# A change to a kernel

A Trainium2 kernel in Tile. Each change is traced through the code before it is run; then its result is given, and at the end why.

## The kernel

This version passes the check below.

~~~python
from contextlib import ExitStack
import concourse.bass as bass
import concourse.tile as tile
from concourse import mybir
from concourse.masks import make_identity
from concourse._compat import with_exitstack
F32 = mybir.dt.float32
I32 = mybir.dt.int32
AF = mybir.ActivationFunctionType
ALU = mybir.AluOpType
AX = mybir.AxisListType
PE = mybir.EngineType.PE
P = 128
B, D, L = 8, 256, 512
NH = 8
H = D // NH
NT = 16
R = D // NT
NTOK = NT * P
NLB = L // P
NCHUNK = 4
TPC = NT // NCHUNK
TC = TPC * P
NEXP = 8
FF = 352
F_TILES = [(0, 128), (128, 128), (256, 96)]
SFF = 2 * FF
NSF = 6
LAST = SFF % P
NGU = 2 * NLB * FF
NWD = len(F_TILES) * L
NBLK = 2 * NTOK // P + NEXP - 1
CPE = NTOK // P
NSURE = NBLK - 3
Q = 32
NQ = P // Q
EPS = 1e-5
WARM = 6
SCALE = 2.5
@with_exitstack
def tile_xattn_moe(
    ctx: ExitStack,
    tc: tile.TileContext,
    x: bass.AP,
    cT: bass.AP,
    toep: bass.AP,
    skip: bass.AP,
    gwT: bass.AP,
    sgu: bass.AP,
    sd: bass.AP,
    egu: bass.AP,
    ed: bass.AP,
    out: bass.AP,
):
    nc = tc.nc
    V, G, A, T, S = nc.vector, nc.gpsimd, nc.scalar, nc.tensor, nc.sync
    ctx.enter_context(tc.manual_schedule())
    PS = bass.MemoryType.PSUM
    def pool(name, bufs=1, stack=ctx, **kw):
        return stack.enter_context(tc.tile_pool(name=name, bufs=bufs, **kw))
    shared_scope, conv_scope, ps_scope = ExitStack(), ExitStack(), ExitStack()
    const = pool("const")
    small = pool("small", 2)
    dram = pool("dram", space=bass.MemoryType.DRAM)
    rows = pool("rows", 4)
    shp = pool("shp", stack=shared_scope)
    cvp = pool("cvp", 3, stack=conv_scope, side="right")
    ps_cv = pool("ps_cv", 3, stack=ps_scope, space=PS)
    ps_gu = pool("ps_gu", 3, stack=ps_scope, space=PS)
    ps_tp = pool("ps_tp", 2, stack=ps_scope, space=PS)
    x1, x2, ctxT, tzs = {}, {}, {}, {}
    def load_tile(t):
        if t < NT:
            x1[t] = cvp.tile([P, L], F32, tag="x1", name=f"x1_{t}")
            S.dma_start(out=x1[t], in_=x[t])
            ctxT[t] = cvp.tile([P, NLB, B, R], F32, tag="ctx", name=f"ctxT_{t}", bufs=6)
            S.dma_start(out=ctxT[t], in_=cT[t])
    def load_residual(t):
        if t < NT:
            x2[t] = shp.tile([P, L], F32, tag="x2", name=f"x2_{t}", bufs=10)
            S.dma_start(out=x2[t], in_=x[t])
    def load_toeplitz(h):
        if h < H:
            tzs[h] = cvp.tile([P, L], F32, tag="tz", name=f"tz_{h}", bufs=4)
            S.dma_start(out=tzs[h], in_=toep[h])
    load_tile(0)
    load_toeplitz(0)
    load_tile(1)
    load_toeplitz(1)
    ones = const.tile([P, P], F32, name="ones")
    G.memset(ones, 1.0)
    filler = rows.tile([P, 2 * P], F32, tag="xg", name="filler")
    G.memset(filler, 0.0)
    ident = const.tile([P, P], F32, name="ident")
    make_identity(nc, ident)
    skip_sb = const.tile([P, D], F32, name="skip_sb")
    S.dma_start(out=skip_sb, in_=skip.partition_broadcast(P))
    gw_sb = const.tile([P, NLB, 32], F32, name="gw_sb")
    G.memset(gw_sb, 0.0)
    S.dma_start(out=gw_sb[:, :, :NEXP], in_=gwT.rearrange("(k p) e -> p k e", p=P))
    load_tile(2)
    load_toeplitz(2)
    rank = const.tile([P, NEXP], F32, name="rank")
    base = const.tile([P, NEXP], F32, name="base")
    for e in range(NEXP):
        G.memset(rank[:, e : e + 1], float(NEXP - e))
        G.memset(base[:, e : e + 1], float(NTOK * e))
    upper = const.tile([P, P], F32, name="upper")
    G.memset(upper, 1.0)
    G.affine_select(
        out=upper,
        in_=upper,
        pattern=[[1, P]],
        compare_op=ALU.is_gt,
        fill=0.0,
        base=0,
        channel_multiplier=-1,
    )
    def iota(name, n, step, mult, base=0, dtype=F32):
        t = const.tile([P, n], dtype, name=name)
        G.iota(
            t,
            pattern=[[step, n]],
            base=base,
            channel_multiplier=mult,
            allow_small_or_imprecise_dtypes=True,
        )
        return t
    tokoff = iota("tokoff", NT, P, 1, base=-NTOK)
    lane = iota("lane", 1, 0, 1)
    blockno = iota("blockno", NBLK, 1, 0)
    thresh = iota("thresh", CPE, P, 0)
    quarter = const.tile([P, 1], F32, name="quarter")
    for q in range(NQ):
        G.memset(quarter[q * Q : (q + 1) * Q], float(q))
    place = const.tile([P, NEXP], F32, name="place")
    G.tensor_copy(place, base)
    xn_d = dram.tile([NTOK + P, L], F32, name="xn_d")
    xv_d = [dram.tile([P, L], F32, name=f"xv_d{t}") for t in range(NT)]
    NCOL = NEXP * CPE
    table = dram.tile([P * NCOL, 2], F32, name="table")
    zero = rows.tile([P, L], F32, tag="xg", name="zero")
    G.memset(zero, 0.0)
    S.dma_start(out=table.rearrange("(p c) f -> p (c f)", p=P), in_=zero[:, : 2 * NCOL])
    S.dma_start(out=xn_d[NTOK:, :], in_=zero)
    S.dma_start(out=out[NTOK:, :], in_=zero)
    wsh = shp.tile([P, NLB, 2 * SFF], F32, name="wsh")
    wshd = shp.tile([P, NSF, L], F32, name="wshd")
    def load_shared():
        S.dma_start(out=wsh, in_=sgu)
        S.dma_start(
            out=wshd[:, : NSF - 1], in_=sd[: (NSF - 1) * P].rearrange("(t p) d -> p t d", p=P)
        )
        for half in range(2):
            S.dma_start(
                out=wshd[half * LAST : (half + 1) * LAST, NSF - 1], in_=sd[(NSF - 1) * P :]
            )
    def stats(mv, n, src):
        st = small.tile([P, V.BN_STATS_DIM], F32, tag="st", name=f"st{n}")
        V.bn_stats(st, src)
        V.bn_aggr(mv, st)
    def rstd_of(mvs, n, m):
        r = small.tile([P, m], F32, tag="rstd", name=f"rstd{n}")
        V.tensor_scalar_add(r, mvs[:, :m, 1], EPS)
        A.activation(r, r, AF.Sqrt)
        V.reciprocal(r, r)
        nb = small.tile([P, 2], F32, tag="nb", name=f"nb{n}")
        V.scalar_tensor_tensor(nb[:, :m], mvs[:, :m, 0], -1.0, r, ALU.mult, ALU.mult)
        return [(r[:, i : i + 1], nb[:, i : i + 1]) for i in range(m)]
    def normed(xn, src, rb):
        A.activation(xn, src, AF.Identity, scale=rb[0], bias=rb[1])
    def transposed(dst, src, n):
        pt = ps_tp.tile([P, NLB, P], F32, tag="tp", name=f"pt{n}")
        for k in range(NLB):
            T.transpose(pt[:, k, :], src[:, k * P : (k + 1) * P], ident)
        A.copy(dst, pt)
    vT, convT, xfT, xn1, xn2 = {}, {}, {}, {}, {}
    def make_vT(t):
        vT[t] = cvp.tile([P, NLB, B, R], F32, tag="vT", name=f"vT_{t}")
        transposed(vT[t].rearrange("p k b r -> p k (b r)"), xn1.pop(t), f"v_{t}")
    xq = {}
    def quarters(key, rows_d):
        xq[key] = cvp.tile([P, NQ, P], F32, tag="xq", name=f"xq_{key[0]}{key[1]}", bufs=3)
        for q in range(NQ):
            S.dma_start(
                out=xq[key][q * Q : (q + 1) * Q],
                in_=rows_d[:, q * P : (q + 1) * P].rearrange("(c b) m -> b c m", b=Q),
            )
    def squares_T(dst, key):
        V.transpose(
            dst.rearrange("p k (c b) -> p c k b", b=Q),
            xq.pop(key).rearrange("p c (k a) -> p c k a", a=Q),
        )
    def first_norm(t, rb):
        xn = cvp.tile([P, NQ, NLB, Q], F32, tag="xn1", name=f"xn1_{t}", bufs=2)
        normed(xn, x1.pop(t).rearrange("p (k s a) -> p s k a", s=NQ, a=Q), rb)
        A.dma_start(out=xv_d[t], in_=xn.rearrange("p s k a -> p (s k a)"))
    def square_vT(t):
        vT[t] = cvp.tile([P, NLB, B, R], F32, tag="vT", name=f"vT_{t}")
        squares_T(vT[t].rearrange("p k b r -> p k (b r)"), ("v", t))
    def second_norm(t, rb):
        xn = cvp.tile([P, L], F32, tag="xn2", name=f"xn2_{t}", bufs=2)
        normed(xn, x2[t], rb)
        A.dma_start(out=xn_d[t * P : (t + 1) * P, :], in_=xn)
        if t < NT - 1:
            return
        xn2[t] = cvp.tile([P, NLB, NQ, Q], F32, tag="xn1", name="xn2_kqa", bufs=2)
        A.copy(xn2[t], xn.rearrange("p (q k a) -> p k q a", q=NQ, a=Q))
    def xfT_of(t):
        c, i = divmod(t, TPC)
        if i == 0:
            xfT[c] = shp.tile([P, NLB, TPC, P], F32, tag="xfT", name=f"xfT_{c}", bufs=2)
        return xfT[c][:, :, i, :]
    def square_xfT(t):
        squares_T(xfT_of(t), ("f", t))
    def make_xfT(t):
        transposed(xfT_of(t), xn2.pop(t).rearrange("p k q a -> p (k q a)"), f"f_{t}")
    kvs = {}
    def head_cols(h):
        t, hh = divmod(h, 2)
        return t, slice(hh * NH, (hh + 1) * NH)
    def make_kv(h):
        if h >= H:
            return
        t, cols = head_cols(h)
        kv = cvp.tile([P, NLB, B, NH, NH], F32, tag="kv", name=f"kv_{h}")
        for mb in range(NLB):
            G.tensor_tensor(
                kv[:, mb],
                vT[t][:, mb, :, cols].unsqueeze(2).to_broadcast([P, B, NH, NH]),
                ctxT[t][:, mb, :, cols].unsqueeze(3).to_broadcast([P, B, NH, NH]),
                ALU.mult,
            )
        kvs[h] = kv
    def conv_products(h):
        kv, tz = kvs.pop(h), tzs.pop(h)
        pss = []
        for lb in range(NLB):
            ps = ps_cv.tile([P, B, NH, NH], F32, tag="cv", name=f"cv_{h}_{lb}")
            for mb in range(lb + 1):
                T.matmul(
                    ps.rearrange("p b j i -> p (b j i)"),
                    lhsT=tz[:, (lb - mb) * P : (lb - mb + 1) * P],
                    rhs=kv[:, mb].rearrange("p b j i -> p (b j i)"),
                    start=(mb == 0),
                    stop=(mb == lb),
                )
            yield ps
    def weigh(h, lb, ps):
        t, cols = head_cols(h)
        if h % 2 == 0 and lb == 0:
            convT[t] = cvp.tile([P, NLB, B, R], F32, tag="conv", name=f"convT_{t}")
        prod = cvp.tile([P, B, NH, NH], F32, tag="prod", name=f"prod_{h}_{lb}", bufs=2)
        V.tensor_tensor(
            prod,
            ps,
            ctxT[t][:, lb, :, cols].unsqueeze(2).to_broadcast([P, B, NH, NH]),
            ALU.mult,
        )
        V.tensor_reduce(convT[t][:, lb, :, cols], prod, AX.X, ALU.add)
    skips, sums = {}, {}
    BY_HEAD = "p k b (h i) -> p (k b h) i"
    def skip_products(t):
        if t >= NT:
            return
        s = cvp.tile([P, NLB, B, R], F32, tag="skip", name=f"skip_{t}")
        G.tensor_tensor(s, vT[t], ctxT[t], ALU.mult)
        flat = s.rearrange("p k b r -> p (k b) r")
        G.tensor_tensor(
            flat,
            flat,
            skip_sb[:, t * R : (t + 1) * R].unsqueeze(1).to_broadcast([P, NLB * B, R]),
            ALU.mult,
        )
        skips[t] = s
    def skip_sum(t):
        if t >= NT:
            return
        sums[t] = small.tile([P, NLB * B * 2], F32, tag="w", name=f"w_{t}")
        V.tensor_reduce(sums[t], skips[t].rearrange(BY_HEAD, i=NH), AX.X, ALU.add)
    def skip_spread(t):
        if t >= NT:
            return
        G.tensor_tensor(
            skips[t].rearrange(BY_HEAD, i=NH),
            ctxT[t].rearrange(BY_HEAD, i=NH),
            sums.pop(t).unsqueeze(2).to_broadcast([P, NLB * B * 2, NH]),
            ALU.mult,
        )
    def add_skip(t):
        V.tensor_tensor(convT[t], convT[t], skips.pop(t), ALU.add)
    res = {}
    def residual_T(t):
        pt = ps_tp.tile([P, NLB, P], F32, tag="tp", name=f"ptr_{t}")
        for k in range(NLB):
            T.transpose(pt[:, k, :], convT[t][:, k].rearrange("p b r -> p (b r)"), ident)
        res[t] = pt
    def add_residual(t):
        V.tensor_tensor(x2[t], x2[t], res.pop(t).rearrange("p k l -> p (k l)"), ALU.add)
    lg, plT, picks = {}, {}, {}
    scatters = []
    def route_logits(c):
        pl = ps_tp.tile([P, TC], F32, tag="tp", name=f"pl_{c}")
        for k in range(NLB):
            T.matmul(
                pl[32 * k : 32 * (k + 1)],
                lhsT=gw_sb[:, k, :],
                rhs=xfT[c][:, k].rearrange("p i t -> p (i t)"),
                start=True,
                stop=True,
            )
        lg[c] = small.tile([P, TC], F32, tag="lg", name=f"lg_{c}")
        A.copy(lg[c], pl)
    def route_T(c):
        plT[c] = ps_tp.tile([P, TPC, P], F32, tag="tp", name=f"plT_{c}")
        for i in range(TPC):
            T.transpose(plT[c][:, i, :], lg[c][:, i * P : (i + 1) * P], ident)
    shape = [P, TPC, NEXP]
    def along(t):
        return t.unsqueeze(2).to_broadcast(shape)
    def route_pick(c):
        def rt(name, s=shape, dtype=F32):
            return small.tile(s, dtype, tag=name, name=f"{name}_{c}")
        logit = rt("logit")
        V.tensor_reduce(
            logit,
            plT.pop(c).rearrange("p i (k e) -> p i e k", k=NLB)[:, :, :NEXP, :],
            AX.X,
            ALU.add,
        )
        score = rt("score")
        A.activation(score, logit, AF.Sigmoid)
        left, key, best = rt("left"), rt("key"), rt("best", [P, TPC])
        top, sel = [], []
        for n in range(2):
            src = left if n else score
            top.append(rt(f"top{n}", [P, TPC]))
            sel.append(rt(f"sel{n}"))
            V.tensor_reduce(top[n], src, AX.X, ALU.max)
            V.tensor_tensor(key, src, along(top[n]), ALU.is_equal)
            V.tensor_tensor(key, key, rank.unsqueeze(1).to_broadcast(shape), ALU.mult)
            V.tensor_reduce(best, key, AX.X, ALU.max)
            V.tensor_tensor(sel[n], key, along(best), ALU.is_equal)
            if n == 0:
                V.scalar_tensor_tensor(left, sel[0], -2.0, score, ALU.mult, ALU.add)
        den = rt("den", [P, TPC])
        V.tensor_tensor(den, top[0], top[1], ALU.add)
        V.tensor_scalar_add(den, den, 1e-20)
        V.reciprocal(den, den)
        V.tensor_scalar_mul(den, den, SCALE)
        entry = rt("entry", [P, TPC, 2, 2])
        for n in range(2):
            V.tensor_copy(entry[:, :, n, 0], tokoff[:, c * TPC : (c + 1) * TPC])
            V.tensor_tensor(entry[:, :, n, 1], top[n], den, ALU.mult)
        mask = rt("mask", [P, TPC + 1, NEXP])
        V.memset(mask[:, TPC], 0.0)
        V.tensor_tensor(mask[:, :TPC], sel[0], sel[1], ALU.add)
        before = rt("before", [P, TPC + 1, NEXP])
        V.memset(before[:, 0], 0.0)
        for i in range(TPC):
            V.tensor_tensor(before[:, i + 1], before[:, i], mask[:, i], ALU.add)
        picks[c] = (sel, entry, mask, before)
    ranks = {}
    def route_ranks(c):
        _, _, mask, before = picks[c]
        ps = ps_tp.tile([P, TPC + 1, NEXP], F32, tag="tp", name=f"rk_{c}")
        T.matmul(
            ps.rearrange("p i e -> p (i e)"),
            lhsT=ones,
            rhs=before.rearrange("p i e -> p (i e)"),
            start=True,
            stop=False,
        )
        T.matmul(
            ps.rearrange("p i e -> p (i e)"),
            lhsT=upper,
            rhs=mask.rearrange("p i e -> p (i e)"),
            start=False,
            stop=True,
        )
        ranks[c] = ps
    def route_places(c):
        def rt(name, s=shape, dtype=F32):
            return small.tile(s, dtype, tag=name, name=f"{name}_{c}")
        sel, entry, _, _ = picks.pop(c)
        ps = ranks.pop(c)
        pos = rt("pos")
        V.tensor_tensor(
            pos, ps[:, :TPC], place.unsqueeze(1).to_broadcast(shape), ALU.add
        )
        V.tensor_tensor(place, place, ps[:, TPC], ALU.add)
        for n in range(2):
            at, to = rt("at"), rt(f"to{n}", [P, TPC], I32)
            V.tensor_tensor(at, pos, sel[n], ALU.mult)
            with nc.allow_low_precision(reason="whole numbers below 2**14"):
                V.tensor_reduce(to, at, AX.X, ALU.add)
            for i in range(TPC):
                ins = G.indirect_dma_start(
                    out=table,
                    out_offset=bass.IndirectOffsetOnAxis(ap=to[:, i : i + 1], axis=0),
                    in_=entry[:, i, n, :],
                    in_offset=None,
                    bounds_check=P * NCOL - 1,
                    oob_is_err=True,
                )
                tc.declare_no_dep(ins.ins, group="table", reason="no two rows have one place")
                tc.add_to_no_dep_group("table", ins.ins)
                scatters.append(ins)
    hTs = {}
    owed = []
    def up_step(c, ft):
        if ft == 0:
            hTs[c] = shp.tile([P, NSF, TC], F32, tag="hT", name=f"hT_{c}")
        rhs = [xfT[c][:, k].rearrange("p i t -> p (i t)") for k in range(NLB)]
        def product(n, m0, m):
            if n and c == NCHUNK - 1:
                ps = ps_cv.tile([P, TC], F32, tag="cv", name=f"gu{n}_{c}_{ft}")
            else:
                ps = ps_gu.tile([P, TC], F32, tag="gu", name=f"gu{n}_{c}_{ft}")
            for k in range(NLB):
                T.matmul(
                    ps, lhsT=wsh[:, k, m0 : m0 + m], rhs=rhs[k], start=(k == 0), stop=(k == NLB - 1)
                )
            return ps
        if ft < NSF - 1:
            w = P
            g = product(0, ft * 2 * P, P)
            u = product(1, ft * 2 * P + P, P)
        else:
            w = LAST
            g = product(0, ft * 2 * P, 2 * w)
            u = g[w:]
        sg = shp.tile([P, TC], F32, tag="sg", name=f"sg_{c}_{ft}", bufs=2)
        A.activation(sg[:w], g[:w], AF.Sigmoid)
        def rest():
            V.tensor_tensor(sg[:w], sg[:w], g[:w], ALU.mult)
            if ft < NSF - 1:
                V.tensor_tensor(hTs[c][:, ft, :], sg, u, ALU.mult)
                return
            for half in range(2):
                V.tensor_tensor(
                    by_half(hTs[c][half * w : (half + 1) * w, ft], half),
                    by_half(sg[:w], half),
                    by_half(u, half),
                    ALU.mult,
                )
        owed.append(rest)
    def by_half(a, half):
        return a.rearrange("p (i h t) -> p i h t", h=2, t=P)[:, :, half]
    pair = []
    def down_step(c, i):
        t = c * TPC + i
        if i % 2 == 0:
            ps = ps_gu.tile([P, L], F32, tag="gu", name=f"dn_{t}")
        else:
            ps = ps_tp.tile([P, L], F32, tag="tp", name=f"dn_{t}")
        for ft in range(NSF - 1):
            T.matmul(
                ps,
                lhsT=hTs[c][:, ft, i * P : (i + 1) * P],
                rhs=wshd[:, ft, :],
                start=(ft == 0),
                stop=False,
            )
        pair.append((t, ps))
        if i % 2 == 0:
            return
        for half, (tt, pp) in enumerate(pair):
            at = slice(half * LAST, (half + 1) * LAST)
            j = tt - c * TPC
            T.matmul(
                pp,
                lhsT=hTs[c][at, NSF - 1, j * P : (j + 1) * P],
                rhs=wshd[at, NSF - 1, :],
                start=False,
                stop=True,
            )
        ready = pair[:]
        pair.clear()
        def rest():
            for tt, pp in ready:
                V.tensor_tensor(x2[tt], pp, x2[tt], ALU.add)
                S.dma_start(out=out[tt * P : (tt + 1) * P, :], in_=x2[tt])
        owed.append(rest)
    steps = []
    for c in range(NCHUNK):
        steps += [(8 * c + 10, up_step, c, ft) for ft in range(NSF)]
        steps += [(8 * c + 10, down_step, c, i) for i in range(TPC)]
    def settle():
        while owed:
            owed.pop(0)()
    def block_experts():
        def g(name, s, dtype=F32):
            return const.tile(s, dtype, name=name)
        V.tensor_tensor(place, place, base, ALU.subtract)
        full = g("full", [P, NEXP, CPE])
        V.tensor_tensor(
            full,
            place.unsqueeze(2).to_broadcast([P, NEXP, CPE]),
            thresh.unsqueeze(1).to_broadcast([P, NEXP, CPE]),
            ALU.is_gt,
        )
        nblk = g("nblk", [P, NEXP])
        V.tensor_reduce(nblk, full, AX.X, ALU.add)
        V.tensor_scalar_max(nblk, nblk, 1.0)
        ends = g("ends", [P, NEXP])
        V.tensor_copy(ends[:, 0:1], nblk[:, 0:1])
        for e in range(1, NEXP):
            V.tensor_tensor(ends[:, e : e + 1], ends[:, e - 1 : e], nblk[:, e : e + 1], ALU.add)
        gap = g("gap", [P, NEXP])
        V.tensor_scalar(gap, nblk, -1.0, float(CPE), ALU.mult, ALU.add)
        full_k = [P, NBLK, NEXP - 1]
        past = g("past", full_k)
        V.tensor_tensor(
            past,
            blockno.unsqueeze(2).to_broadcast(full_k),
            ends[:, : NEXP - 1].unsqueeze(1).to_broadcast(full_k),
            ALU.is_ge,
        )
        ek = g("ek", [P, NBLK], I32)
        with nc.allow_low_precision(reason="whole numbers below 8"):
            V.tensor_reduce(ek, past, AX.X, ALU.add)
        V.tensor_tensor(
            past, past, gap[:, : NEXP - 1].unsqueeze(1).to_broadcast(full_k), ALU.mult
        )
        col = g("col", [P, NBLK])
        V.tensor_reduce(col, past, AX.X, ALU.add)
        V.tensor_tensor(col, col, blockno, ALU.add)
        pick = g("pick", [P, NBLK])
        V.tensor_scalar(pick, col, lane, None, ALU.is_equal)
        used = g("used", [P, 1], I32)
        V.tensor_copy(used, ends[:, NEXP - 1 :])
        return ek, pick, used
    def load_table():
        tab = const.tile([P, P, 2], F32, name="tab")
        ins = S.dma_start(
            out=tab.rearrange("p b f -> p (b f)"),
            in_=table.rearrange("(p b) f -> p (b f)", b=P),
        )
        for s in scatters:
            tc.add_manual_dep(
                ins.ins,
                s.ins.name,
                mybir.DependencyInfo(mybir.DependencyClass.Sync, mybir.DependencyReason.DATA),
                reason="the table's rows come from all of them",
            )
        return tab
    def slots(tab, pick):
        def g(name, s, dtype=F32):
            return const.tile(s, dtype, name=name)
        by_quarter = g("by_quarter", [P, NQ, NQ, Q])
        V.tensor_copy(
            by_quarter,
            tab[:, :, 0]
            .rearrange("p (c b) -> p c b", b=Q)
            .unsqueeze(2)
            .to_broadcast([P, NQ, NQ, Q]),
        )
        ps = ps_tp.tile([P, 2 + NQ, NBLK], F32, tag="tp", name="slots_ps")
        for f in range(2):
            T.matmul(ps[:, f, :], lhsT=tab[:, :, f], rhs=pick, start=True, stop=True)
        for c in range(NQ):
            T.matmul(
                ps[:, 2 + c, :],
                lhsT=by_quarter[:, c].rearrange("p q b -> p (q b)"),
                rhs=pick,
                start=True,
                stop=True,
            )
        spare = g("spare", [P, NBLK])
        V.tensor_scalar(spare, ps[:, 0, :], 0.0, lane, ALU.is_equal, ALU.mult)
        row = g("row", [P, NBLK], I32)
        V.scalar_tensor_tensor(row, ps[:, 0, :], float(NTOK), spare, ALU.add, ALU.add)
        gate = g("gate", [P, NBLK])
        V.tensor_copy(gate, ps[:, 1, :])
        src = g("src", [P, NQ, NBLK], I32)
        for c in range(NQ):
            V.tensor_scalar_add(spare, ps[:, 2 + c, :], float(NTOK))
            V.tensor_scalar(src[:, c], spare, float(NQ), quarter, ALU.mult, ALU.add)
        return src, row, gate
    def first_norms(ts):
        mv = small.tile([P, 2, V.BN_AGGR_DIM], F32, tag="mv", name=f"mvp_{ts[0]}")
        for n, t in enumerate(ts):
            stats(mv[:, n, :], f"p_{t}", x1[t])
        r = rstd_of(mv, f"p_{ts[0]}", len(ts))
        for n, t in enumerate(ts):
            xn1[t] = cvp.tile([P, L], F32, tag="xn1", name=f"xn1_{t}", bufs=2)
            normed(xn1[t], x1.pop(t), r[n])
    first_norms([0])
    warm = ps_gu.tile([P, 2 * P], F32, tag="gu", name="warm")
    for _ in range(WARM):
        T.matmul(warm, lhsT=ones, rhs=filler, start=True, stop=True)
    make_vT(0)
    make_kv(0)
    first_norms([1])
    skip_products(0)
    make_kv(1)
    todo = iter(steps)
    done = 0
    def step():
        nonlocal done
        _, f, *a = next(todo)
        f(*a)
        done += 1
    for h in range(H):
        t, odd = divmod(h, 2)
        load_toeplitz(h + 3)
        if not odd:
            load_tile(t + 3)
            load_residual(t)
        if h == 3:
            load_shared()
        settle()
        pss = list(conv_products(h))
        weigh(h, 0, pss[0])
        ns, rs = [], None
        if odd:
            mvs = small.tile([P, 2, V.BN_AGGR_DIM], F32, tag="mv", name=f"mv_{h}")
            if t > 0:
                add_residual(t - 1)
                stats(mvs[:, len(ns), :], f"2_{t}", x2[t - 1])
                ns.append(("xn2", t - 1))
            if t + 2 < NT:
                stats(mvs[:, len(ns), :], f"1_{t}", x1[t + 2])
                ns.append(("xn1", t + 2))
            rs = rstd_of(mvs, f"_{h}", len(ns))
        else:
            if t > 0:
                add_skip(t - 1)
        weigh(h, 1, pss[1])
        if not odd and t > 0:
            if t + 1 < NT:
                square_vT(t + 1)
            if t > 1:
                square_xfT(t - 2)
        for (tag, tt), rb in sorted(zip(ns, rs or ()), key=lambda n: n[0]):
            (second_norm if tag == "xn2" else first_norm)(tt, rb)
        for tag, tt in sorted(ns):
            if tag == "xn1":
                quarters(("v", tt), xv_d[tt])
            else:
                quarters(("f", tt), xn_d[tt * P : (tt + 1) * P, :])
        c, r = divmod(h - 10, 8)
        if c >= 0:
            if r == 2:
                route_pick(c)
            if r == 4:
                route_places(c)
        weigh(h, 2, pss[2])
        if odd or h == 0:
            skip_sum(t + odd)
        weigh(h, 3, pss[3])
        if h == 0:
            make_vT(1)
        if not odd:
            skip_spread(t)
        make_kv(h + 2)
        if not odd:
            skip_products(t + 1)
        while done < min((h - 9) * 5 // 4, len(steps)) and steps[done][0] <= h:
            step()
        if not odd and t > 0:
            residual_T(t - 1)
        if c >= 0:
            if r == 0:
                route_logits(c)
            if r == 1:
                route_T(c)
            if r == 3:
                route_ranks(c)
    last_t, last_c = NT - 1, NCHUNK - 1
    settle()
    add_skip(last_t)
    square_xfT(last_t - 1)
    step()
    residual_T(last_t)
    settle()
    add_residual(last_t)
    mvs = small.tile([P, 2, V.BN_AGGR_DIM], F32, tag="mv", name="mv_last")
    stats(mvs[:, 0, :], "2_last", x2[last_t])
    second_norm(last_t, rstd_of(mvs, "_last", 1)[0])
    step()
    make_xfT(last_t)
    conv_scope.close()
    wgu_pool = pool("wgu", side="right", reuse_waits="tile")
    wgu_sb = wgu_pool.tile([P, NEXP, NGU], F32, name="wgu_sb")
    for e in range(NEXP):
        S.dma_start(out=wgu_sb[:, e], in_=egu[e])
    step()
    assert done == len(steps) - NSF - TPC
    route_logits(last_c)
    settle()
    step()
    route_T(last_c)
    route_pick(last_c)
    settle()
    step()
    route_ranks(last_c)
    route_places(last_c)
    ek, pick, used = block_experts()
    tab = load_table()
    settle()
    for _ in range(3):
        step()
        settle()
    src, row, gate = slots(tab, pick)
    step()
    settle()
    xn_q = xn_d.rearrange("t (q l) -> (t q) l", q=NQ)
    xgs, xTs, eks = {}, {}, {}
    def gather(k):
        if k >= NBLK:
            return
        xgs[k] = rows.tile([P, NQ, P], F32, tag="xg", name=f"xg_{k}")
        for c in range(NQ):
            G.indirect_dma_start(
                out=xgs[k][:, c, :],
                out_offset=None,
                in_=xn_q,
                in_offset=bass.IndirectOffsetOnAxis(ap=src[:, c, k : k + 1], axis=0),
                bounds_check=(NTOK + P) * NQ - 1,
                oob_is_err=True,
            )
    def load_ek(k):
        if k < NBLK:
            eks[k] = nc.values_load(
                ek[0:1, k : k + 1], engines=[PE], min_val=0, max_val=min(k, NEXP - 1),
                skip_runtime_bounds_check_because="a block's expert is a count of at most seven",
            )
    def block_T(k):
        if k >= NBLK:
            return
        xTs[k] = rows.tile([P, NLB, NQ, Q], F32, tag="xT", name=f"xT_{k}", bufs=3)
        V.transpose(
            xTs[k].rearrange("p k c b -> p c k b"),
            xgs.pop(k).rearrange("p c (k a) -> p c k a", a=Q),
        )
    AHEAD = 2
    for k in range(AHEAD + 2):
        gather(k)
    for k in range(AHEAD):
        load_ek(k)
    for k in range(TPC):
        step()
        settle()
        if k <= AHEAD:
            block_T(k)
    ps_scope.close()
    shared_scope.close()
    wd_pool = pool("wd", reuse_waits="tile")
    wd_sb = wd_pool.tile([P, NEXP, NWD], F32, name="wd_sb")
    for e in range(NEXP):
        wde = wd_sb[:, e].rearrange("p (t d) -> p t d", d=L)
        S.dma_start(
            out=wde[:, 0:2, :], in_=ed[e, 0 : 2 * P].rearrange("(t p) d -> p t d", p=P)
        )
        S.dma_start(out=wde[: FF - 2 * P, 2, :], in_=ed[e, 2 * P : FF])
    blk = pool("blk", 3, reuse_waits="tile")
    ps_b = pool("ps_b", 2, space=PS, reuse_waits="tile")
    NF = len(F_TILES)
    hs, hTb = {}, {}
    def block_up(k, last):
        n = min(k + 1, NEXP)
        ps = ps_b.tile([P, 2, L], F32, tag="up", name=f"up_{k}")
        wk = wgu_sb[:, :n].rearrange("p e f -> p (e f)")
        for m in range(2):
            for j in range(NLB):
                T.matmul(
                    ps[:, m, :FF],
                    lhsT=xTs[k][:, j].rearrange("p c b -> p (c b)"),
                    rhs=wk[:, bass.ds(eks[k] * NGU + (m * NLB + j) * FF, FF)],
                    start=(j == 0),
                    stop=(j == NLB - 1),
                )
        hk = blk.tile([P, FF], F32, tag="h", name=f"h_{k}")
        A.activation(hk, ps[:, 0, :FF], AF.Sigmoid)
        V.tensor_tensor(hk, hk, ps[:, 0, :FF], ALU.mult)
        xTs.pop(k)
        if not last:
            V.tensor_tensor(hk, hk, ps[:, 1, :FF], ALU.mult)
            hs[k] = hk
            return
        hp = blk.tile([P, NF, NQ, Q], F32, tag="hp", name=f"hp_{k}", bufs=1)
        for q0, q1, n in ((0, NQ - 1, NF), (NQ - 1, NQ, NF - 1)):
            squares = slice(q0 * NF * Q, (q0 * NF + (q1 - q0) * n) * Q)
            V.tensor_tensor(
                hp[:, :n, q0:q1].rearrange("p t q a -> p q t a"),
                hk[:, squares].rearrange("p (q t a) -> p q t a", t=n, a=Q),
                ps[:, 1, squares].rearrange("p (q t a) -> p q t a", t=n, a=Q),
                ALU.mult,
            )
        hs[k] = hp
    def last_hT(k):
        hp = hs.pop(k).rearrange("p t q a -> p (t q a)")
        pt = ps_b.tile([P, NF, P], F32, tag="dn", name=f"hT_ps_{k}")
        hT = blk.tile([P, NF, NQ, Q], F32, tag="hT", name=f"hTb_{k}")
        for ft, (f0, fw) in enumerate(F_TILES):
            T.transpose(pt[:fw, ft], hp[:, f0 : f0 + fw], ident)
        A.copy(hT[:, : NF - 1].rearrange("p t c b -> p t (c b)"), pt[:, : NF - 1])
        V.tensor_copy(hT[:fw, NF - 1].rearrange("p c b -> p (c b)"), pt[:fw, NF - 1])
        hTb[k] = hT
    def block_hT(k):
        hk = hs.pop(k)
        hT = blk.tile([P, NF, NQ, Q], F32, tag="hT", name=f"hTb_{k}")
        for c in range(NQ):
            for q in range(NQ):
                n = min(NF, FF // Q - q * NF)
                V.transpose(
                    hT[q * Q : (q + 1) * Q, :n, c],
                    hk[c * Q : (c + 1) * Q, q * NF * Q : (q * NF + n) * Q].rearrange(
                        "p (t a) -> p t a", a=Q
                    ),
                )
        hTb[k] = hT
    def block_down(k):
        n = min(k + 1, NEXP)
        ps = ps_b.tile([P, L], F32, tag="dn", name=f"y_{k}")
        wk = wd_sb[:, :n].rearrange("p e f -> p (e f)")
        hT = hTb.pop(k)
        for ft, (_, fw) in enumerate(F_TILES):
            T.matmul(
                ps,
                lhsT=hT[:fw, ft].rearrange("p c b -> p (c b)"),
                rhs=wk[:fw, bass.ds(eks[k] * NWD + ft * L, L)],
                start=(ft == 0),
                stop=(ft == NF - 1),
            )
        y = blk.tile([P, L], F32, tag="y", name=f"ys_{k}", bufs=3)
        A.activation(y, ps, AF.Copy, scale=gate[:, k : k + 1])
        G.indirect_dma_start(
            out=out,
            out_offset=bass.IndirectOffsetOnAxis(ap=row[:, k : k + 1], axis=0),
            in_=y,
            in_offset=None,
            bounds_check=NTOK + P - 1,
            oob_is_err=True,
            compute_op=ALU.add,
        )
    def blocks(first, end):
        for k in range(first, end):
            if k + AHEAD < end:
                load_ek(k + AHEAD)
                if k > first:
                    block_T(k + AHEAD)
            if k + AHEAD + 2 < end:
                gather(k + AHEAD + 2)
            if k < end - 1:
                block_up(k, False)
                block_hT(k)
                if k - 2 >= first:
                    block_down(k - 2)
            else:
                block_down(k - 2)
                block_up(k, True)
                block_down(k - 1)
                last_hT(k)
                block_down(k)
    more = nc.values_load(
        used[0:1, 0:1], min_val=NEXP, max_val=NBLK,
        skip_runtime_bounds_check_because="the rows fill at most so many blocks",
    )
    blocks(0, NSURE)
    with tc.If(more > NSURE):
        for k in range(NSURE, NBLK):
            gather(k)
        for k in range(NSURE, NBLK):
            block_T(k)
            if k < NSURE + AHEAD:
                load_ek(k)
        blocks(NSURE, NBLK)
def _laid_out(a):
    import numpy as np
    def by_quarter(w):
        return w.reshape(NQ, NLB, Q, -1).transpose(1, 0, 2, 3).reshape(L, -1)
    toep = np.zeros((H, P, L), np.float32)
    for p in range(P):
        toep[:, p, p:] = a["L0_xattn_k"][:, : L - p]
    x = a["x"].reshape(B, NT, R, L).transpose(1, 0, 2, 3).reshape(NT, P, L)
    c = a["ctx_2048"].reshape(B, NT, R, NLB, P)
    g, u = a["L0_ffn_shared_wg"].T, a["L0_ffn_shared_wu"].T
    cols = [w[:, f : f + P] for f in range(0, SFF, P) for w in (g, u)]
    sgu = np.concatenate(cols, axis=1)
    sgu = by_quarter(sgu).reshape(NLB, P, 2 * SFF).transpose(1, 0, 2)
    gu = np.stack([a["L0_ffn_exp_wg"], a["L0_ffn_exp_wu"]], axis=1)
    gu = gu.reshape(NEXP, 2, FF, NQ, NLB, Q).transpose(0, 3, 5, 1, 4, 2)
    nf = len(F_TILES)
    squares = [q * nf + t for t in range(nf) for q in range(NQ) if q * nf + t < FF // Q]
    order = [s * Q + a for s in squares for a in range(Q)]
    return {
        "x": x,
        "cT": c.transpose(1, 4, 3, 0, 2),
        "toep": toep,
        "skip": a["fside_S2_0"],
        "gwT": by_quarter(a["L0_ffn_gate_w"].T),
        "sgu": sgu,
        "sd": a["L0_ffn_shared_wd"].T,
        "egu": gu.reshape(NEXP, P, NGU),
        "ed": a["L0_ffn_exp_wd"].transpose(0, 2, 1)[:, order],
    }
def kernel(**inputs):
    import numpy as _np
    import concourse.bacc as _bacc
    from concourse.bass_utils import run_bass_kernel_spmd as _run
    given = _laid_out({n: _np.asarray(v) for n, v in inputs.items()})
    nc = _bacc.Bacc("TRN2", target_bir_lowering=False, num_devices=1)
    arrays, args = {}, []
    for name, a in given.items():
        a = _np.ascontiguousarray(a)
        arrays[f"in_{name}_dram"] = a
        args.append(
            nc.dram_tensor(
                f"in_{name}_dram", a.shape, mybir.dt.from_np(a.dtype), kind="ExternalInput"
            ).ap()
        )
    args.append(nc.dram_tensor("out_0_dram", (NTOK + P, L), F32, kind="ExternalOutput").ap())
    with tile.TileContext(nc) as tc:
        tile_xattn_moe(tc, *args)
    r = _run(nc, [arrays], core_ids=[0])
    o = r.results[0]["out_0_dram"][:NTOK].reshape(NT, B, R, L)
    return _np.ascontiguousarray(o.transpose(1, 0, 2, 3)).reshape(B, D, L)
~~~

## The check

Each version is built for the chip and then run in the instruction-level simulator with its race detector on. The run must end, and the outputs must be finite and agree with the reference within bounds. A version can fail by a data race, a semaphore race, a deadlock, NaN or inf, wrong values, a read of memory that it has not written, or a refusal by the build. The simulator fills memory that was never written with NaN and refuses most reads of bytes that still belong to an earlier tile. Tile gives a tile its slot at its first write; tiles of one tag take their slots in the order in which the code first writes them, while other ready work may be reordered; a deadlock over slots is found when the kernel is built.

## Change 1, to the kernel above

~~~diff
--- before.py
+++ after.py
@@ -34,7 +34,16 @@
 NSURE = NBLK - 3
 Q = 32
 NQ = P // Q
+HP = P // 2
+SIN, SOUT = (0, 1, 0, 1), (0, 1, 1, 0)
+BIN = (2, 3, 0, 1)
+STRAIGHT, TURNED = (6, 7, 2, 3, 2, 5, 4), (4, 5, 3, 2)
+TZ = [(d, d - 1) for d in STRAIGHT] + [(d - 1, d) for d in TURNED] + [(1, 0), (0, 1)]
+NTZ = len(TZ) * HP
+TZ_AT = {(0, 3): 0, (2, 3): 2, (0, 1): 3, (0, 2): 5, (1, 3): 7, (1, 2): 9}
+TZ_10, TZ_01 = 11, 12
 EPS = 1e-5
+CTXBUFS, TZBUFS = 5, 3
 WARM = 6
 SCALE = 2.5
 @with_exitstack
@@ -42,6 +51,7 @@
     ctx: ExitStack,
     tc: tile.TileContext,
     x: bass.AP,
+    xv: bass.AP,
     cT: bass.AP,
     toep: bass.AP,
     skip: bass.AP,
@@ -65,23 +75,22 @@
     rows = pool("rows", 4)
     shp = pool("shp", stack=shared_scope)
     cvp = pool("cvp", 3, stack=conv_scope, side="right")
-    ps_cv = pool("ps_cv", 3, stack=ps_scope, space=PS)
-    ps_gu = pool("ps_gu", 3, stack=ps_scope, space=PS)
+    ps_acc = pool("ps_acc", 6, stack=ps_scope, space=PS)
     ps_tp = pool("ps_tp", 2, stack=ps_scope, space=PS)
     x1, x2, ctxT, tzs = {}, {}, {}, {}
     def load_tile(t):
         if t < NT:
             x1[t] = cvp.tile([P, L], F32, tag="x1", name=f"x1_{t}")
-            S.dma_start(out=x1[t], in_=x[t])
-            ctxT[t] = cvp.tile([P, NLB, B, R], F32, tag="ctx", name=f"ctxT_{t}", bufs=6)
+            S.dma_start(out=x1[t], in_=xv[t])
+            ctxT[t] = cvp.tile([P, NLB + 2, B, R], F32, tag="ctx", name=f"ctxT_{t}", bufs=CTXBUFS)
             S.dma_start(out=ctxT[t], in_=cT[t])
     def load_residual(t):
-        if t < NT:
-            x2[t] = shp.tile([P, L], F32, tag="x2", name=f"x2_{t}", bufs=10)
+        if 0 <= t < NT:
+            x2[t] = shp.tile([P, L], F32, tag="x2", name=f"x2_{t}", bufs=9)
             S.dma_start(out=x2[t], in_=x[t])
     def load_toeplitz(h):
         if h < H:
-            tzs[h] = cvp.tile([P, L], F32, tag="tz", name=f"tz_{h}", bufs=4)
+            tzs[h] = cvp.tile([P, NTZ], F32, tag="tz", name=f"tz_{h}", bufs=TZBUFS)
             S.dma_start(out=tzs[h], in_=toep[h])
     load_tile(0)
     load_toeplitz(0)
@@ -99,7 +108,6 @@
     G.memset(gw_sb, 0.0)
     S.dma_start(out=gw_sb[:, :, :NEXP], in_=gwT.rearrange("(k p) e -> p k e", p=P))
     load_tile(2)
-    load_toeplitz(2)
     rank = const.tile([P, NEXP], F32, name="rank")
     base = const.tile([P, NEXP], F32, name="base")
     for e in range(NEXP):
@@ -225,27 +233,51 @@
         t, cols = head_cols(h)
         kv = cvp.tile([P, NLB, B, NH, NH], F32, tag="kv", name=f"kv_{h}")
         for mb in range(NLB):
+            at = BIN.index(mb)
             G.tensor_tensor(
                 kv[:, mb],
-                vT[t][:, mb, :, cols].unsqueeze(2).to_broadcast([P, B, NH, NH]),
-                ctxT[t][:, mb, :, cols].unsqueeze(3).to_broadcast([P, B, NH, NH]),
+                vT[t][:, at, :, cols].unsqueeze(2).to_broadcast([P, B, NH, NH]),
+                ctxT[t][:, at, :, cols].unsqueeze(3).to_broadcast([P, B, NH, NH]),
                 ALU.mult,
             )
         kvs[h] = kv
     def conv_products(h):
-        kv, tz = kvs.pop(h), tzs.pop(h)
-        pss = []
-        for lb in range(NLB):
-            ps = ps_cv.tile([P, B, NH, NH], F32, tag="cv", name=f"cv_{h}_{lb}")
-            for mb in range(lb + 1):
-                T.matmul(
-                    ps.rearrange("p b j i -> p (b j i)"),
-                    lhsT=tz[:, (lb - mb) * P : (lb - mb + 1) * P],
-                    rhs=kv[:, mb].rearrange("p b j i -> p (b j i)"),
-                    start=(mb == 0),
-                    stop=(mb == lb),
-                )
-            yield ps
+        kv, tz = kvs.pop(h).rearrange("p k b j i -> p k (b j i)"), tzs.pop(h)
+        pss = [
+            ps_acc.tile([P, B, NH, NH], F32, tag="acc", name=f"cv_{h}_{lb}") for lb in range(NLB)
+        ]
+        banks = [ps.rearrange("p b j i -> p (b j i)") for ps in pss]
+        half = slice(0, HP), slice(HP, P)
+        whole = slice(0, P)
+        left = [[lb + 1] * 2 for lb in range(NLB)]
+        def product(lb, mb, at, rows, cols):
+            here = [n for n in range(2) if cols.start <= n * HP < cols.stop]
+            first = left[lb][here[0]] == lb + 1
+            for n in here:
+                left[lb][n] -= 1
+            T.matmul(
+                banks[lb][cols],
+                lhsT=tz[rows, at * HP : (at + len(here)) * HP],
+                rhs=kv[rows, mb],
+                start=first,
+                stop=left[lb][here[0]] == 0,
+            )
+        def diagonal():
+            for lb in range(NLB):
+                product(lb, lb, TZ_01 if SIN[lb] else TZ_10, whole, half[1 - SOUT[lb]])
+            for lb in range(NLB):
+                product(lb, lb, TZ_10 if SIN[lb] else TZ_01, half[SIN[lb]], half[SOUT[lb]])
+        if h == 0:
+            order = [(0, 1), (0, 2), (0, 3), (1, 2), (1, 3), None, (2, 3)]
+        else:
+            order = [None, (0, 1), (0, 2), (1, 2), (0, 3), (1, 3), (2, 3)]
+        for pair in order:
+            if pair is None:
+                diagonal()
+            else:
+                mb, lb = pair
+                product(lb, mb, TZ_AT[pair], whole, whole)
+        return pss
     def weigh(h, lb, ps):
         t, cols = head_cols(h)
         if h % 2 == 0 and lb == 0:
@@ -254,7 +286,7 @@
         V.tensor_tensor(
             prod,
             ps,
-            ctxT[t][:, lb, :, cols].unsqueeze(2).to_broadcast([P, B, NH, NH]),
+            ctxT[t][:, 2 + lb, :, cols].unsqueeze(2).to_broadcast([P, B, NH, NH]),
             ALU.mult,
         )
         V.tensor_reduce(convT[t][:, lb, :, cols], prod, AX.X, ALU.add)
@@ -264,7 +296,7 @@
         if t >= NT:
             return
         s = cvp.tile([P, NLB, B, R], F32, tag="skip", name=f"skip_{t}")
-        G.tensor_tensor(s, vT[t], ctxT[t], ALU.mult)
+        G.tensor_tensor(s, vT[t], ctxT[t][:, :NLB], ALU.mult)
         flat = s.rearrange("p k b r -> p (k b) r")
         G.tensor_tensor(
             flat,
@@ -277,13 +309,17 @@
         if t >= NT:
             return
         sums[t] = small.tile([P, NLB * B * 2], F32, tag="w", name=f"w_{t}")
-        V.tensor_reduce(sums[t], skips[t].rearrange(BY_HEAD, i=NH), AX.X, ALU.add)
+        s = skips[t].rearrange(BY_HEAD, i=NH)
+        n = 2 * B * 2
+        V.tensor_reduce(sums[t][:, :n], s[:, n:], AX.X, ALU.add)
+        V.tensor_reduce(sums[t][HP:, n:], s[:HP, :n], AX.X, ALU.add)
+        V.tensor_reduce(sums[t][:HP, n:], s[HP:, :n], AX.X, ALU.add)
     def skip_spread(t):
         if t >= NT:
             return
         G.tensor_tensor(
             skips[t].rearrange(BY_HEAD, i=NH),
-            ctxT[t].rearrange(BY_HEAD, i=NH),
+            ctxT[t][:, 2:].rearrange(BY_HEAD, i=NH),
             sums.pop(t).unsqueeze(2).to_broadcast([P, NLB * B * 2, NH]),
             ALU.mult,
         )
@@ -413,10 +449,7 @@
             hTs[c] = shp.tile([P, NSF, TC], F32, tag="hT", name=f"hT_{c}")
         rhs = [xfT[c][:, k].rearrange("p i t -> p (i t)") for k in range(NLB)]
         def product(n, m0, m):
-            if n and c == NCHUNK - 1:
-                ps = ps_cv.tile([P, TC], F32, tag="cv", name=f"gu{n}_{c}_{ft}")
-            else:
-                ps = ps_gu.tile([P, TC], F32, tag="gu", name=f"gu{n}_{c}_{ft}")
+            ps = ps_acc.tile([P, TC], F32, tag="acc", name=f"gu{n}_{c}_{ft}")
             for k in range(NLB):
                 T.matmul(
                     ps, lhsT=wsh[:, k, m0 : m0 + m], rhs=rhs[k], start=(k == 0), stop=(k == NLB - 1)
@@ -451,7 +484,7 @@
     def down_step(c, i):
         t = c * TPC + i
         if i % 2 == 0:
-            ps = ps_gu.tile([P, L], F32, tag="gu", name=f"dn_{t}")
+            ps = ps_acc.tile([P, L], F32, tag="acc", name=f"dn_{t}")
         else:
             ps = ps_tp.tile([P, L], F32, tag="tp", name=f"dn_{t}")
         for ft in range(NSF - 1):
@@ -587,7 +620,7 @@
             xn1[t] = cvp.tile([P, L], F32, tag="xn1", name=f"xn1_{t}", bufs=2)
             normed(xn1[t], x1.pop(t), r[n])
     first_norms([0])
-    warm = ps_gu.tile([P, 2 * P], F32, tag="gu", name="warm")
+    warm = ps_acc.tile([P, 2 * P], F32, tag="acc", name="warm")
     for _ in range(WARM):
         T.matmul(warm, lhsT=ones, rhs=filler, start=True, stop=True)
     make_vT(0)
@@ -604,14 +637,16 @@
         done += 1
     for h in range(H):
         t, odd = divmod(h, 2)
-        load_toeplitz(h + 3)
+        load_toeplitz(h + 2)
         if not odd:
             load_tile(t + 3)
+            load_residual(t - 1)
+        elif t == NT - 1:
             load_residual(t)
         if h == 3:
             load_shared()
         settle()
-        pss = list(conv_products(h))
+        pss = conv_products(h)
         weigh(h, 0, pss[0])
         ns, rs = [], None
         if odd:
@@ -868,15 +903,35 @@
             if k < NSURE + AHEAD:
                 load_ek(k)
         blocks(NSURE, NBLK)
+def _orders():
+    import numpy as np
+    l = np.arange(L).reshape(NLB, 2, HP)
+    ins = [l[mb, ::-1] if SIN[mb] else l[mb] for mb in BIN]
+    outs = [l[lb, ::-1] if SOUT[lb] else l[lb] for lb in range(NLB)]
+    return [np.concatenate(o).reshape(L) for o in (ins, outs)]
 def _laid_out(a):
     import numpy as np
     def by_quarter(w):
         return w.reshape(NQ, NLB, Q, -1).transpose(1, 0, 2, 3).reshape(L, -1)
-    toep = np.zeros((H, P, L), np.float32)
-    for p in range(P):
-        toep[:, p, p:] = a["L0_xattn_k"][:, : L - p]
+    _, outs = _orders()
+    a = {n: v[..., outs] if v.shape[-1] == L and n != "L0_xattn_k" else v for n, v in a.items()}
+    a["L0_ffn_shared_wd"], a["L0_ffn_exp_wd"] = (
+        a["L0_ffn_shared_wd"][outs],
+        a["L0_ffn_exp_wd"][:, outs],
+    )
+    ins = np.argsort(outs)[_orders()[0]]
+    lag = np.arange(HP)[None, :] - np.arange(HP)[:, None]
+    padded = np.concatenate([np.zeros((H, P), np.float32), a["L0_xattn_k"]], axis=1)
+    toep = np.concatenate(
+        [
+            np.concatenate([padded[:, P + d * HP + lag] for d in above_below], axis=1)
+            for above_below in TZ
+        ],
+        axis=2,
+    )
     x = a["x"].reshape(B, NT, R, L).transpose(1, 0, 2, 3).reshape(NT, P, L)
-    c = a["ctx_2048"].reshape(B, NT, R, NLB, P)
+    c = a["ctx_2048"].reshape(B, NT, R, L)
+    c = np.concatenate([c[..., ins], c[..., 2 * P :]], axis=-1).reshape(B, NT, R, NLB + 2, P)
     g, u = a["L0_ffn_shared_wg"].T, a["L0_ffn_shared_wu"].T
     cols = [w[:, f : f + P] for f in range(0, SFF, P) for w in (g, u)]
     sgu = np.concatenate(cols, axis=1)
@@ -888,6 +943,7 @@
     order = [s * Q + a for s in squares for a in range(Q)]
     return {
         "x": x,
+        "xv": x[..., ins],
         "cT": c.transpose(1, 4, 3, 0, 2),
         "toep": toep,
         "skip": a["fside_S2_0"],
@@ -916,5 +972,5 @@
     with tile.TileContext(nc) as tc:
         tile_xattn_moe(tc, *args)
     r = _run(nc, [arrays], core_ids=[0])
-    o = r.results[0]["out_0_dram"][:NTOK].reshape(NT, B, R, L)
+    o = r.results[0]["out_0_dram"][:NTOK, _np.argsort(_orders()[1])].reshape(NT, B, R, L)
     return _np.ascontiguousarray(o.transpose(1, 0, 2, 3)).reshape(B, D, L)
~~~

### Trace

1. Hunks in order.
- Constants: `HP`=64, half orders `SIN`/`SOUT`/`BIN`, 13 Toeplitz entries, `NTZ`=832.
- New input `xv`.
- PSUM: `ps_cv`+`ps_gu` become `ps_acc` (6), beside `ps_tp` (2). ctx becomes 6 blocks × 5 bufs, x2 9 bufs, tz 832 columns × 3 bufs.
- Early `load_toeplitz(2)` removed.
- `make_kv` reads block `BIN.index(mb)`.
- `conv_products`: half-partition matmuls, counted start/stop.
- `weigh`, `skip_products`, `skip_spread`: new ctx slices. `skip_sum`: three reduces.
- `up_step`, `down_step`, `warm` move to tag "acc".
- Loop: tz two heads ahead, residual loaded later.
- Host: permuted columns, new toep, output un-permuted.

2. Layouts, naming the 64-wide halves 0..7.
- `ins`: (4,5), (7,6), (0,1), (3,2).
- `outs`: (0,1), (3,2), (5,4), (6,7).
- `argsort(outs)[ins]` applied to the permuted x yields the original x in `ins` order.
- ctxT = 4 `ins` blocks + `c[..., 2*P:]`, so `ctxT[:, 2+lb]` = (0,1), (3,2), (5,4), (6,7). That is `outs`, as `weigh` and `skip_spread` need.
- `BIN.index` gives kv blocks (0,1), (3,2), (4,5), (7,6).
- wg, wu, gate are permuted on their last axis. The wd arrays end in 704 and 352, so only the explicit row permutation touches them. The norms do not depend on column order.
- The input shapes are not printed; the reshapes fit a last axis of 512 for `ctx_2048`.

3. Toeplitz entries (d for upper rows, d for lower rows): 0:(6,5) 1:(7,6) 2:(2,1) 3:(3,2) 4:(2,1) 5:(5,4) 6:(4,3) 7:(3,4) 8:(4,5) 9:(2,3) 10:(1,2) 11:(1,0) 12:(0,1). The needed d is output half minus input half.
- (0,3): outputs 6,7 → (6,5),(7,6) = 0,1.
- (2,3): (2,1),(3,2) = 2,3.
- (0,1): outputs 3,2 → (3,2),(2,1) = 3,4.
- (0,2): (5,4),(4,3) = 5,6.
- (1,3): inputs 3,2 → (3,4),(4,5) = 7,8.
- (1,2): (2,3),(1,2) = 9,10.

All six agree with `TZ_AT`. Indices into `padded` span 128−63=65 to 128+448+63=639, inside 640, and negative lags read zeros.

4. Diagonal.
- lb0: whole rows to half[1] (output 1) with (1,0); upper rows, d=0, to output 0.
- lb1: (0,1) to half[0] (output 3); lower rows (input 2), d=0 of entry 11, to half[1] (output 2).
- lb2: (1,0) to half[0] (output 5); upper rows (input 4) to half[1] (output 4).
- lb3: (0,1) to half[1] (output 7); lower rows (input 6) to half[0] (output 6).

Every causal pair of halves is covered once.

5. Do two starts in one bank wipe a partial sum? For h≥1 the diagonal comes first and each half gets `first` = True. The Trainium skill, PSUM — Partial Sum Buffer, says a start clears bits only over the quadrants it writes, and groups in different quadrants of one bank are independent. Partitions 0–63 and 64–127 are disjoint quadrants. The whole products that follow find `left` < lb+1 and accumulate. For lb3 `left` runs 4→3 (diagonal), 2, 1, 0, with stop on (2,3). For h=0, (0,1), (0,2), (0,3) start all 128 partitions, lb0 starts in the diagonal, and the rest add. All 128 partitions × 512 columns are written before `weigh` reads.

6. Row-tile collision? The four K=64 matmuls write `banks[0..3]`, four live tiles and hence four banks, so no two row tiles share a bank. Row and column starts are 0 or 64. At h=0 the full-array (2,3) follows the row-tile write to bank 3 directly. The Trainium skill, TensorE: Matmul & The Clock Gate, states that matmuls start and end in program order, and that overlap arises for differing row groups. The full product uses rows 64–127 too, so it cannot run beside that tile.

7. `skip_sum`, n=32, two blocks of 16. `sums[:, :32]` takes `ins` blocks 2,3, equal to `outs` blocks 0,1. `sums[:HP, 32:]` needs halves 5 and 6, which are the lower partitions of `ins` blocks 0,1: `s[HP:, :n]`. `sums[HP:, 32:]` needs 4 and 7: `s[:HP, :n]`. All 128×64 elements are written. Each reduce has a single SBUF input starting at 0 or 64, so the two-input quadrant rule cannot apply; Tile tracks the read by `skip_spread`.

8. "acc" slots. Banks: 6+2=8. Steps done: h10:1, h13:5, h15:7, h16:8, h17:10, h31:27. At h13 two up steps hold 4 slots; their `rest` runs in `settle()` at h14, ahead of `weigh` on VectorE, and needs no h14 product. `dn_0` (h15) stays live through h16: 1+4=5. At h17 `dn_2` is made after `settle()` has issued the readers of `dn_0`. In the tail a `settle()` follows within a step or two, with at most 3 slots held. No cycle forms.

9. SBUF slots.
- tz: `tz_{h+2}` needs the slot of `tz_{h-1}`, freed by the previous head's matmuls. Head 2's tile now loads at h=0, so the removed load leaves no gap.
- ctx: tile t+3 at h=2t needs tile t−2, last read at h=2t−3.
- x2: tile t−1 loads at h=2t, first read by `add_residual(t-1)` at h=2t+1; t=0 is skipped by `0 <= t`. x2_15 loads at h31. x2_9 (h20) needs x2_0, stored at h17. x2_13 (h28) needs x2_4 (h25). x2_15 needs x2_6 (h26). The stores precede these loads on the sync queue.

10. Space in bytes per partition, 32-byte padding assumed.
- shp: 22528+12288+18432+16384+12288+4096 = 86016.
- cvp: x1 6144, ctx 15360, tz 9984, vT 6144, xq 6144, xn1 4096, xn2 4096, kv 24576, conv 6144, prod 4096, skip 6144 = 92928.
- rows: 8192+6144 = 14336.
- const: 9952; small: 2×4032 = 8064.

Total 211296. The Trainium skill, SBUF — State Buffer, gives about 208 KiB usable, leaving about 1,500. The earlier peak was the `wgu` phase: 90112+88064+14336+18016 = 210528. The new peak is 768 higher; the `wgu` phase now drops to 208480.

11. Weighing. The permutations, table offsets, flags and slot lifetimes all close. The remaining risks, in the order met: the SBUF margin of about 1.5 KiB at build, then the half-bank starts. The riskiest new access is `banks[lb][cols]` started per half and then accumulated whole; `first = left[lb][here[0]] == lb + 1` closes it, giving each quadrant pair exactly one start. The version is expected to pass.

Verdict before the run: it passes the check (chance of passing: 77 in 100).

### Result

The version passed the check. It also gave the right result on a Trainium2 chip.

## Why change 1 passed

A near version failed with a data race:

~~~text
PsumBankConflict: PSUM bank conflict (core 0): PE WRITE(cv_0_0_228) and the earlier PE WRITE(cv_0_0_228) both use PSUM bank 3, partitions 64-95, and nothing orders them: the earlier instruction is PE instruction #17 and engine PE is only synchronized with PE instructions through #10. PSUM collision: two Tensor Engine matmuls from different row tiles (stationary operands at SBUF partitions 0 and 64, tiling mode 64x64) write the same PSUM bank quadrant (partitions 64-127 and 64-127) without ordering. The PE array runs different row tiles of one tiling mode concurrently; on trn2 this is NRT error 1004 (PSUM_COLLISION) at 4 or more fp32 columns per matmul and silently wrong sums at 1-2 columns.
[cut]
~~~

From that version to this one:

~~~diff
--- before.py
+++ after.py
@@ -38,11 +38,9 @@
 SIN, SOUT = (0, 1, 0, 1), (0, 1, 1, 0)
 BIN = (2, 3, 0, 1)
-STRAIGHT, TURNED, BOTH = (6, 7, 2, 3, 2, 5, 4), (4, 5, 3, 2), (0, 1, 0)
-TZ = (
-    [(d, d - 1) for d in STRAIGHT] + [(d - 1, d) for d in TURNED] + [(d, d) for d in BOTH]
-)
+STRAIGHT, TURNED = (6, 7, 2, 3, 2, 5, 4), (4, 5, 3, 2)
+TZ = [(d, d - 1) for d in STRAIGHT] + [(d - 1, d) for d in TURNED] + [(1, 0), (0, 1)]
 NTZ = len(TZ) * HP
 TZ_AT = {(0, 3): 0, (2, 3): 2, (0, 1): 3, (0, 2): 5, (1, 3): 7, (1, 2): 9}
-TZ_AB, TZ_BA = 11, 12
+TZ_10, TZ_01 = 11, 12
 EPS = 1e-5
 CTXBUFS, TZBUFS = 5, 3
@@ -250,42 +248,34 @@
         ]
         banks = [ps.rearrange("p b j i -> p (b j i)") for ps in pss]
-        begun = [False] * NLB
-        def product(lb, mb, at, rows, cols, stop, start=False):
-            w = cols.stop - cols.start
+        half = slice(0, HP), slice(HP, P)
+        whole = slice(0, P)
+        left = [[lb + 1] * 2 for lb in range(NLB)]
+        def product(lb, mb, at, rows, cols):
+            here = [n for n in range(2) if cols.start <= n * HP < cols.stop]
+            first = left[lb][here[0]] == lb + 1
+            for n in here:
+                left[lb][n] -= 1
             T.matmul(
                 banks[lb][cols],
-                lhsT=tz[rows, at * HP : at * HP + w],
+                lhsT=tz[rows, at * HP : (at + len(here)) * HP],
                 rhs=kv[rows, mb],
-                start=start or not begun[lb],
-                stop=stop,
-            )
-            begun[lb] = True
-        whole, upper, lower = slice(0, P), slice(0, HP), slice(HP, P)
-        half = (upper, lower)
-        def below(lb, mbs):
-            for mb in mbs:
-                product(lb, mb, TZ_AT[mb, lb], whole, whole, mb == lb - 1)
+                start=first,
+                stop=left[lb][here[0]] == 0,
+            )
         def diagonal():
-            for b0 in range(0, NLB, 2):
-                for lb in (b0, b0 + 1):
-                    if lb > 0:
-                        at = TZ_BA if SOUT[lb] else TZ_AB
-                        product(lb, lb, at, half[SIN[lb]], whole, False)
-                        continue
-                    for n in range(2):
-                        product(0, 0, TZ_AB + n, upper, half[n], n == 0, True)
             for lb in range(NLB):
-                product(
-                    lb, lb, TZ_AB, half[1 - SIN[lb]], half[1 - SOUT[lb]], lb == 0 or h == 0 and lb < 3
-                )
+                product(lb, lb, TZ_01 if SIN[lb] else TZ_10, whole, half[1 - SOUT[lb]])
+            for lb in range(NLB):
+                product(lb, lb, TZ_10 if SIN[lb] else TZ_01, half[SIN[lb]], half[SOUT[lb]])
         if h == 0:
-            for mb, lb in ((0, 1), (0, 2), (0, 3), (1, 2), (1, 3)):
-                product(lb, mb, TZ_AT[mb, lb], whole, whole, False)
-            diagonal()
-            product(3, 2, TZ_AT[2, 3], whole, whole, True)
+            order = [(0, 1), (0, 2), (0, 3), (1, 2), (1, 3), None, (2, 3)]
         else:
-            diagonal()
-            for lb in range(1, NLB):
-                below(lb, range(lb))
+            order = [None, (0, 1), (0, 2), (1, 2), (0, 3), (1, 3), (2, 3)]
+        for pair in order:
+            if pair is None:
+                diagonal()
+            else:
+                mb, lb = pair
+                product(lb, mb, TZ_AT[pair], whole, whole)
         return pss
     def weigh(h, lb, ps):
~~~

The weakest place is `diagonal()`, where K=64 matmuls from different row tiles may run at once. The deciding rule comes from the Trainium skill, PSUM — Partial Sum Buffer: two TensorE writes from different row tiles of one tiling mode into one bank × quadrant collide. The message agrees.

In the near version, `product(0, 0, TZ_AB + n, upper, half[n], n == 0, True)` with n=1 wrote partitions 64–127 of `banks[0]` from rows 0–63. The later loop's `half[1 - SIN[lb]], half[1 - SOUT[lb]]` wrote the same partitions from rows 64–127. This is likely the reported pair: `cv_0_0_228`, stationary operands at partitions 0 and 64, mode 64x64. Queue order alone did not separate them.

The passing version merges both contributions into one matmul: `product(lb, lb, TZ_01 if SIN[lb] else TZ_10, whole, half[1 - SOUT[lb]])`. The new table entries `(1, 0), (0, 1)` stack the two 64-row lags that it needs.

Each of the four banks now gets one K=64 matmul per head, on `half[SOUT[lb]]`, the half that the merged matmul does not write. `first = left[lb][here[0]] == lb + 1` gives each half exactly one start. The right result on the chip supports both points.

The trace in hindsight. Step 6 decided it: one K=64 matmul per bank, so no two row tiles share a bank. Step 11 ranked the SBUF margin and the half-bank starts as the main risks, while the near version broke on the row-tile conflict.

Step 10's total of 211296 against about 208 KiB recounts, but it rested on assumed 32-byte padding and on the unprinted `BN_STATS_DIM` and `BN_AGGR_DIM`. Steps 2 and 3 rested on unprinted input shapes. Step 6's claim that product (2,3) cannot run beside the row tile was an inference.

The build settles the space doubt. The right result on the chip supports the layouts, the per-half starts and that adjacency.

To carry over. When a matmul is split into 64-row pieces, list for each PSUM bank the rows and output partitions of every piece, and check that no two row tiles of one tiling mode write the same bank × quadrant with only queue order between them.
